# A change to a kernel

A Trainium2 kernel in raw Bass. Each change is traced through the code before it is run; then its result is given, and at the end why.

## The inputs

From the reference program:

~~~python
kernel_name = 'mk_vit_tower_postln_d2_tok_img256_r4_8ef08d'
~~~

The reference program's inputs, by name, type and shape:

~~~text
x: float32 [64, 1, 84, 84]
L0_tok_W: float32 [7, 64]
L0_tok_b: float32 [64]
L0_attn_Q: float32 [64, 64]
L0_attn_K: float32 [64, 64]
L0_attn_V: float32 [64, 64]
L0_ffn_Wr: float32 [64, 8]
L0_ffn_br: float32 [8]
L0_ffn_W1: float32 [8, 64, 64]
L0_ffn_b1: float32 [8, 64]
L0_ffn_g1: float32 [8, 64]
L0_ffn_be1: float32 [8, 64]
L0_ffn_m1: float32 [8, 64]
L0_ffn_v1: float32 [8, 64]
L0_ffn_W2: float32 [8, 64, 64]
L0_ffn_b2: float32 [8, 64]
L0_ffn_g2: float32 [8, 64]
L0_ffn_be2: float32 [8, 64]
L0_ffn_m2: float32 [8, 64]
L0_ffn_v2: float32 [8, 64]
L0_ffn_Wo: float32 [8, 64, 64]
L0_ffn_bo: float32 [8, 64]
L1_attn_E: float32 [64, 256]
L1_attn_Dx: float32 [256, 64]
L1_attn_Dy: float32 [256, 64]
L1_ffn_W_gat: float32 [64, 16]
L1_ffn_att_src: float32 [4, 4]
L1_ffn_att_dst: float32 [4, 4]
L1_ffn_b_gat: float32 [16]
L1_ffn_ln_gamma: float32 [16]
L1_ffn_ln_beta: float32 [16]
L1_ffn_W1: float32 [4, 64, 128]
L1_ffn_b1: float32 [4, 128]
L1_ffn_W2: float32 [4, 128, 64]
L1_ffn_b2: float32 [4, 64]
L1_ffn_edge_index: int32 [2, 262144]
~~~

## The kernel

This version passes the check below. Parts that the changes do not touch are left out, as marked.

~~~python
from contextlib import ExitStack
import numpy as np
import concourse.bass as bass
from concourse import mybir
ALU = mybir.AluOpType
ACT = mybir.ActivationFunctionType
F32 = mybir.dt.float32
BF16 = mybir.dt.bfloat16
I32 = mybir.dt.int32
AX_X = mybir.AxisListType.X
B, IMG = 64, 84
T, D = 64, 64
NTOK = B * T
P = 128
NC = NTOK // P
TILE = 512
NT = NTOK // TILE
CPT = TILE // P
# ... lines 19 to 89 left out
    def __init__(self, eng, sem, base=0):
        self.eng, self.sem, self.base, self.n = eng, sem, base, 0
# ... lines 92 to 108 left out
    st = ExitStack()
    st.sb = lambda name, shape, dt=F32: st.enter_context(nc.sbuf_tensor(name, shape, dt))
    st.sem = lambda name: new_semaphore(nc, G, name)
    return st
def new_semaphore(nc, G, name):
    G.semaphores.append(nc.alloc_semaphore(name=name))
# ... lines 115 to 119 left out
    G.semaphores = []
# ... lines 121 to 123 left out
    def __init__(self, st, name, x, out, sq, xc=None):
# ... lines 125 to 167 left out
class ToFeatures:
# ... lines 169 to 173 left out
    def tensor(self, pe, G):
        for k in range(NT):
            if self.per:
                pe.wait_ge(self.ready, k * CPT // LC + 1)
            for i in range(CPT):
                ins = pe.transpose(G.bank[k][0:D, i * P:(i + 1) * P], self.src[:, k * CPT + i, :], G.ident[:, :])
            ins.then_inc(self.turned, 1)
    def scalar(self, act, G):
        for k in range(0, NT, 2):
            act.wait_ge(self.turned, k + 1)
            act.copy(self.dst[:, k * TILE:(k + 1) * TILE], G.bank[k][0:D, :]).then_inc(self.kept_act, 1)
    def vector(self, dve, G):
        for k in range(1, NT, 2):
            dve.wait_ge(self.turned, k + 1)
            dve.tensor_copy(self.dst[:, k * TILE:(k + 1) * TILE], G.bank[k][0:D, :]).then_inc(self.kept_dve, 1)
    def wait(self, eng):
        eng.wait_ge(self.kept_act, NT // 2)
        eng.wait_ge(self.kept_dve, NT // 2)
def tokens_and_counts(nc, G, A):
    with stage(nc, G) as st:
# ... lines 194 to 210 left out
        zero = st.sb("zero_weights", [P, P], BF16)
# ... lines 212 to 242 left out
        with nc.Block() as block:
            @block.sync
            def _(sp):
# ... lines 246 to 252 left out
                sp.dma_start(G.ident[:, :], A["c_ident"]).then_inc(c_in, 16)
            @block.scalar
            def _(act):
# ... lines 256 to 261 left out
                act.copy(srcf[:, :], e_i[:, 0, :]).then_inc(float_s, 1)
                act.copy(dstf[:, :], e_i[:, 1, :]).then_inc(float_s, 1)
                act.wait_ge(lo_ready, 1)
                act.copy(lo[:, :], e_i[:, 1, :]).then_inc(float_s, 1)
                act.wait_ge(key_ready, 1)
                act.activation(G.keys[:, CAND:CAND + EW], srcf[:, :], ACT.Copy, bias=-1.0).then_inc(float_s, 1)
                for k in range(4):
                    act.wait_ge(wj_mm, k + 1)
                    act.copy(Wj[:, 8 * k:8 * k + 8, :], G.bank[4 + k][0:IMG, :]).then_inc(wj_kept, 1)
                for k in range(4):
                    act.wait_ge(rows_mm, k + 1)
                    act.copy(Y[:, :, 16 * k:16 * k + 16, :].rearrange("w v b i -> w b v i"),
# ... lines 274 to 304 left out
            def _(pe):
# ... lines 306 to 327 left out
                def count(u):
                    for e in range(W):
                        ins = pe.matmul(G.bank[0][:, 0:64], hot[u][:, :, e], hot[u][:, 64:P, e], start=False,
                                        stop=True, skip_group_check=True)
# ... lines 332 to 335 left out
                pe.matmul(G.bank[0][:, 0:64], zero[:, :], zero[:, 0:64], start=True, stop=True)
# ... lines 337 to 352 left out
            def _(dve):
                o = Steps(dve, own)
                dve.memset(zero[:, :], 0.0).then_inc(zero_s, 1)
# ... lines 356 to 412 left out
                    ins.then_inc(split_s, 1)
                dve.wait_ge(far_mm, 1)
                o.then(dve.tensor_copy(G.n_far[:, :], G.bank[1][:, 0:NC]))
def batch_rounds(G, eng):
    return (eng.value_load(G.rounds[0:1, 0:1], min_val=1, max_val=EW // 16),
            eng.value_load(G.batches[0:1, 0:1], min_val=1, max_val=EW // SORTED))
def scatter_round(G, A, pool, j, scat):
    for t in range(16 * j, 16 * j + 16):
        pool.indirect_dma_start(A["slots"], bass.IndirectOffsetOnAxis(ap=G.slot_idx[:, t:t + 1], axis=0),
                                G.slot_key[:, t:t + 1], None, bounds_check=NSLOT - 1,
                                oob_is_err=False).then_inc(scat, 16)
def scatter_last_batch(G, A, pool, scat, rounds):
    m, n = batch_rounds(G, pool)
    for j in rounds:
        with pool.If(m - n * RB > j - RB):
            scatter_round(G, A, pool, j, scat)
def wait_for_scatter(G, pool, scat, rounds):
    m, n = batch_rounds(G, pool)
    for j in rounds:
        with pool.If(m - n * RB > j - RB):
            if j == rounds[-1]:
                pool.wait_ge(scat, 256 * len(rounds))
            else:
                with pool.If(m - n * RB < j + 2 - RB):
                    pool.wait_ge(scat, 256 * (j - rounds[0] + 1))
def attention0_and_sort(nc, G, A):
    with stage(nc, G) as st:
        Qw = st.sb("q_w", [D, D])
        Kw = st.sb("k_w", [D, D])
        IV = st.sb("ident_v", [D, 2 * D])
        GT = st.sb("g_t", [D, D])
        Z = st.sb("z", [D, NTOK])
        HV = st.sb("h_and_v", [P, NC, 2 * D])
        other = st.sb("other_image", [P, P])
        S = st.sb("scores", [P, NC, P])
        ET = st.sb("probs_t", [P, NC, P])
        nmax = st.sb("neg_max", [P, NC])
        rmax = st.sb("row_max", [P, NC])
        rsum = st.sb("row_sum", [P, NC])
        rinv = st.sb("row_inv", [P, NC])
        R = st.sb("attn_sum", [P, NC, D])
        par_in = st.sem("attn0_params_in")
        g_mm = st.sem("g_mm")
        g_kept = st.sem("g_kept")
        z_mm, z_act, hv_mm, hv_act = st.sem("z_mm"), st.sem("z_kept"), st.sem("hv_mm"), st.sem("hv_kept")
        s_mm, s_max, s_neg, s_exp = st.sem("scores_mm"), st.sem("scores_max"), st.sem("scores_neg"), st.sem("probs")
        t_mm, t_act = st.sem("probs_turned"), st.sem("probs_t_kept")
        o_mm = st.sem("attn_out_mm")
        own_a = st.sem("attn0_dve_steps")
        rinv_s = st.sem("row_inv_ready")
        ln = LayerNorm(st, "ln0", R, G.tm, S[:, 0:NC // 2, :].rearrange("p c (u d) -> p (c u) d", u=2))
        tf = ToFeatures(st, "ln0_turn", G.tm, G.hT, ln.normed, True)
        iota = st.sb("bins_iota", [P, P], BF16)
        later_f = st.sb("later_f32", [P, P])
        later = st.sb("later", [P, P], BF16)
        upto = st.sb("upto", [P, P], BF16)
        zero = st.sb("zero_bf", [P, P], BF16)
        ones = st.sb("ones_bf", [P, P], BF16)
        none = st.sb("empty_slots", [P, PART])
        sk = st.sb("sorted_keys", [P, SORTED])
        k_i = st.sb("key_i", [P, SORTED], I32)
        full_i = st.sb("bin_raw_i", [P, SORTED], I32)
        bin_i = st.sb("bin_i", [P, SORTED], I32)
        loc_i = st.sb("loc_i", [P, SORTED], I32)
        pad = st.sb("pad_f", [P, SORTED])
        pad_i = st.sb("pad_i", [P, SORTED], I32)
        bin_f = st.sb("bin_f", [P, SORTED])
        bin_b = st.sb("bin_bf16", [P, SORTED], BF16)
        cont = st.sb("same_bin_as_before", [P, SORTED])
        pos = st.sb("place_in_run", [P, SORTED])
        rank = st.sb("rank_f", [P, SORTED])
        rank_i = st.sb("rank_i", [P, SORTED], I32)
        hot = st.sb("bin_one_hot", [P, SORTED, P], BF16)
        prod = st.sb("rank_prod", [P, 16, P], F32)
        tmax = st.sb("bin_max", [P, 1])
        tmx = st.sb("bin_max_all", [P, 1])
        p_i = st.sb("parts_i", [P, 1], I32)
        iota_s, c_in, none_s, none_in = st.sem("iota_s"), st.sem("later_in"), st.sem("empty_ready"), st.sem("emptied")
        tri_s, own0, own, hot_s = (st.sem("triangles"), st.sem("sort_dve_setup"), st.sem("sort_dve_steps"),
                                   st.sem("bin_one_hots"))
# ... lines 493 to 499 stand in the diff
        with nc.Block() as block:
            @block.gpsimd
            def _(pool):
                pool.iota(iota[:, :], [[1, P]], base=0, channel_multiplier=0,
                          allow_small_or_imprecise_dtypes=True).then_inc(iota_s, 1)
                pool.wait_ge(none_in, 16)
                m, n = batch_rounds(G, pool)
                with pool.Fori(0, n) as b:
                    pool.wait_ge(idx_s, b + 1)
                    pool.sem_inc(seen, 1)
                    with pool.If(n - b > 1):
                        for j in range(RB):
                            scatter_round(G, A, pool, j, scat)
                        pool.wait_ge(scat, b * (16 * SORTED) + 16 * SORTED)
                        pool.sem_inc(free, 1)
                pool.wait_ge(cnt_s, 1)
                pool.partition_all_reduce(tmx[:, :], tmax[:, :], P, bass.bass_isa.ReduceOp.max).then_inc(cmax_s, 1)
                scatter_last_batch(G, A, pool, scat_last, range(0, EARLY))
                wait_for_scatter(G, pool, scat_last, range(0, EARLY))
            @block.sync
            def _(sp):
                sp.dma_start(Qw[:, :], A["L0_attn_Q"]).then_inc(par_in, 16)
                sp.dma_start(Kw[:, :], A["L0_attn_K"]).then_inc(par_in, 16)
                sp.dma_start(IV[:, 0:D], A["c_ident"][0:D, 0:D]).then_inc(par_in, 16)
                sp.dma_start(IV[:, D:2 * D], A["L0_attn_VT"]).then_inc(par_in, 16)
                sp.dma_start(other[:, :], A["c_other"]).then_inc(par_in, 16)
                sp.dma_start(later_f[:, :], A["c_later"]).then_inc(c_in, 16)
                sp.wait_ge(none_s, 1)
                sp.dma_start(A["slots"].rearrange("(p s) o -> p (s o)", p=P)[:, 0:PART], none[:, :]).then_inc(none_in, 16)
                sp.wait_ge(none_in, 16)
            @block.tensor
            def _(pe):
                pe.wait_ge(par_in, 80)
                pe.matmul(G.bank[0][0:D, 0:D], Qw[:, :], Kw[:, :], start=True, stop=True).then_inc(g_mm, 1)
                pe.wait_ge(g_kept, 1)
                for k in range(NT):
                    pe.matmul(G.bank[k][0:D, :], GT[:, :], G.hT[:, k * TILE:(k + 1) * TILE],
                              start=True, stop=True).then_inc(z_mm, 1)
                for k in range(NT):
                    pe.wait_ge(z_act, k + 1)
                    for i in range(CPT):
                        c = slice((k * CPT + i) * P, (k * CPT + i + 1) * P)
                        ins = pe.matmul(G.bank[k][:, i * P:(i + 1) * P], Z[:, c], G.hT[:, c], start=True, stop=True)
                    ins.then_inc(s_mm, 1)
                for k in range(NT):
                    pe.wait_ge(s_max, (k + 1) * CPT)
                    for i in range(CPT):
                        c = k * CPT + i
# ... lines 548 to 567 stand in the diff
                    return pe.matmul(count, weights, x, start=start, stop=True, skip_group_check=True)
                add(zero[:, :], zero[:, :], start=True)
                m, n = batch_rounds(G, pe)
                with pe.Fori(0, n) as b:
                    def count_round(j):
                        pe.wait_ge(hot_s, b * RB + (j + 1))
                        for t in range(16 * j, 16 * j + 16):
                            add(later[:, :], hot[:, t, :])
                    for j in range(ALWAYS):
                        count_round(j)
                    for js in ASKED:
                        with pe.If(m - b * RB > js[0]):
                            for j in js:
                                count_round(j)
                    add(zero[:, :], zero[:, :]).then_inc(rank_mm, 1)
                    def total_rounds(js):
                        for t in range(16 * js[0], 16 * js[-1] + 16):
                            pe.matmul(total, ones[:, :], hot[:, t, :], start=False, stop=True, skip_group_check=True)
                    total_rounds(range(ALWAYS))
# ... lines 587 to 598 stand in the diff
                act.wait_ge(g_mm, 1)
                act.copy(GT[:, :], G.bank[0][0:D, 0:D]).then_inc(g_kept, 1)
                for k in range(NT):
                    act.wait_ge(z_mm, k + 1)
                    act.copy(Z[:, k * TILE:(k + 1) * TILE], G.bank[k][0:D, :]).then_inc(z_act, 1)
                for k in range(NT):
                    act.wait_ge(hv_mm, k + 1)
                    act.copy(HV[:, k * CPT:(k + 1) * CPT, :], G.bank[k][:, :]).then_inc(hv_act, 1)
                for k in range(NT):
                    act.wait_ge(s_neg, k + 1)
                    for c in range(k * CPT, (k + 1) * CPT):
                        act.activation(S[:, c, :], S[:, c, :], ACT.Exp, bias=nmax[:, c:c + 1],
# ... lines 611 to 617 stand in the diff
            def _(dve):
                dve.memset(none[:, :], -1.0).then_inc(none_s, 1)
                dve.memset(ones[:, :], 1.0)
                dve.memset(zero[:, :], 0.0).then_inc(tri_s, 1)
                f0 = Steps(dve, own0)
                dve.wait_ge(c_in, 16)
                dve.tensor_copy(later[:, :], later_f[:, :])
                dve.tensor_scalar(upto[:, :], later_f[:, :], -1.0, 1.0, ALU.mult, ALU.add).then_inc(tri_s, 1)
                f0.mark(dve.memset(cont[:, 0:1], 0.0))
                f0.wait()
                dve.wait_ge(iota_s, 1)
                m, n = batch_rounds(G, dve)
                wide = dve.value_load(G.wide[0:1, 0:1], min_val=0, max_val=1)
                def rounds_of(o, b, work):
                    for j in range(ALWAYS):
                        work(j)
                    o.wait()
                    dve.sem_inc(seen_dve, 1)
                    for js in ASKED:
                        at, j = o.n, js[0]
                        with dve.If(m - b * RB > j):
                            for i in js:
                                work(i)
                            o.wait()
                            dve.sem_inc(seen_dve, 1)
                        with dve.If(m - b * RB < j + 1):
                            dve.wait_ge(o.sem, o.base + at)
                            dve.sem_inc(o.sem, o.n - at)
                def sort_batch(o, b):
                    def sort_round(keys):
                        def work(j):
                            for h in range(2):
                                top = sk[:, 16 * j + 8 * h:16 * j + 8 * h + 8]
                                o.then(dve.max(top, keys))
                                dve.sem_inc(seen_dve, 1)
                                o.then(dve.match_replace(keys, top, keys, -1.0))
                                dve.sem_inc(seen_dve, 1)
                        return work
                    o.then(dve.memset(sk[:, :], -1.0))
                    dve.sem_inc(seen_dve, 1)
                    for is_wide, keys in ((0, cand), (1, both)):
                        at = o.n
                        with dve.If(wide > 0) if is_wide else dve.If(wide < 1):
                            rounds_of(o, b, sort_round(keys))
                        with dve.If(wide < 1) if is_wide else dve.If(wide > 0):
                            dve.wait_ge(o.sem, o.base + at)
                            dve.sem_inc(o.sem, o.n - at)
                    o.wait()
                sort_batch(f0, 0)
                oa = Steps(dve, own_a)
                dve.memset(G.ln_eps[:, :], LN_EPS)
                dve.wait_ge(par_in, 80)
                for k in range(NT):
                    dve.wait_ge(s_mm, k + 1)
                    for i in range(CPT):
                        c = k * CPT + i
                        ins = dve.tensor_tensor_reduce(out=S[:, c, :], in0=G.bank[k][:, i * P:(i + 1) * P],
                                                       in1=other[:, :], scale=1.0, scalar=-3e38, op0=ALU.add,
                                                       op1=ALU.max, accum_out=rmax[:, c:c + 1])
                        ins.then_inc(s_max, 1)
                    dve.wait_ge(s_max, (k + 1) * CPT)
                    dve.tensor_scalar(nmax[:, k * CPT:(k + 1) * CPT], rmax[:, k * CPT:(k + 1) * CPT], -1.0, None,
                                      ALU.mult).then_inc(s_neg, 1)
                with dve.Fori(0, n) as b:
                    o = Steps(dve, own, b * PER)
                    o.then(dve.memset(rank[:, :], 0.0))
                    o.mark(dve.tensor_scalar(pad[:, :], sk[:, :], 0.0, None, ALU.is_lt))
                    o.then(dve.tensor_copy(k_i[:, :], sk[:, :]))
                    o.then(dve.tensor_scalar(full_i[:, :], k_i[:, :], 17, None, ALU.arith_shift_right))
                    dve.wait_ge(sum_mm, b)
                    o.mark(dve.tensor_copy(bin_f[:, :], full_i[:, :]))
                    o.then(dve.tensor_copy(bin_b[:, :], full_i[:, :]))
                    dve.sem_inc(seen_dve, 1)
                    def one_hots(j):
                        c = slice(16 * j, 16 * j + 16)
                        o.then(dve.tensor_tensor(hot[:, c, :], iota[:, :].unsqueeze(1).to_broadcast([P, 16, P]),
                                                 bin_b[:, c].unsqueeze(2).to_broadcast([P, 16, P]), ALU.is_equal))
                        dve.sem_inc(hot_s, 1)
                    for j in range(ALWAYS):
                        one_hots(j)
                    dve.sem_inc(seen_dve, 1)
                    for js in ASKED:
                        here = o.n
                        with dve.If(m - b * RB > js[0]):
                            for j in js:
                                one_hots(j)
                            dve.sem_inc(seen_dve, 1)
# ... lines 705 to 725 left out
                    dve.sem_inc(seen_dve, 1)
# ... lines 727 to 735 left out
                    dve.sem_inc(read_s, 1)
# ... lines 737 to 741 left out
                    with dve.If(n - b > 1):
                        sort_batch(o, b + 1)
                        dve.sem_inc(seen_dve, 1)
# ... lines 745 to 749 left out
                dve.wait_ge(sum_mm, n)
                dve.tensor_tensor_reduce(out=prod[:, 0, :], in0=G.bank[7][:, 0:P], in1=G.ident[:, :], scale=1.0,
# ... lines 752 to 764 left out
                dve.wait_ge(s_exp, NC)
                oa.then(dve.reciprocal(rinv[:, :], rsum[:, :]))
                for k in range(4):
                    c = slice(8 * k, 8 * k + 8)
                    dve.wait_ge(o_mm, k + 1)
                    oa.then(dve.tensor_tensor(R[:, c, :], G.bank[k][:, :].rearrange("p (c d) -> p c d", d=D),
                                             rinv[:, c].unsqueeze(2).to_broadcast([P, 8, D]), ALU.mult))
                    oa.then(dve.tensor_tensor(R[:, c, :], R[:, c, :], HV[:, c, 0:D], ALU.add))
                ln.vector(dve)
                tf.vector(dve, G)
def experts0(nc, G, A):
    with stage(nc, G) as st:
# ... lines 777 to 806 left out
        l1_mm, l1_s, l2_mm, l2_s, gw_s, o_mm, o_s = (st.sem("e0_l1_mm"), st.sem("e0_l1_relu"), st.sem("e0_l2_mm"),
# ... lines 808 to 811 left out
        G.middle_written = st.sem("slots_written_1")
        NW = 6 + 2 * NPAIR
        with nc.Block() as block:
# ... lines 815 to 834 left out
            def _(pe):
# ... lines 836 to 841 left out
                pe.transpose(G.bank[6][0:EXP0, 0:P], gate[:, :], G.ident[:, :]).then_inc(gT_mm, 1)
# ... lines 843 to 860 left out
                def out(k):
# ... lines 862 to 864 left out
                    for i in range(CPT):
# ... lines 866 to 869 left out
                    ins.then_inc(o_mm, 1)
                N = NT * NPAIR
# ... lines 872 to 878 left out
                out(NT - 1)
                tf.tensor(pe, G)
            @block.scalar
            def _(act):
# ... lines 883 to 891 left out
                N = NT * NPAIR
# ... lines 893 to 909 left out
            def residual(dve, k):
                dve.wait_ge(o_mm, k + 1)
                c = slice(k * CPT, (k + 1) * CPT)
                dve.tensor_tensor(R[:, c, :], G.bank[4 + k % 2][:, 0:CPT * D].rearrange("p (c d) -> p c d", d=D),
                                  G.tm[:, c, :], ALU.add).then_inc(o_s, 1)
            @block.vector
            def _(dve):
# ... lines 917 to 940 left out
                for n in range(NT * NPAIR):
                    k, q = n // NPAIR, n % NPAIR
                    dve.wait_ge(l2_s, n + 1)
                    if q == 0 and k >= 2:
                        dve.wait_ge(o_mm, k - 1)
# ... lines 946 to 950 left out
                residual(dve, NT - 1)
                dve.wait_ge(o_s, NT)
# ... lines 953 to 957 left out
def sort_list(G, dve, o, rounds, seen=None):
# ... lines 959 to 971 left out
def attention1(nc, G, A):
    with stage(nc, G) as st:
# ... lines 974 to 979 left out
        CH = [NC, P]
# ... lines 981 to 986 left out
        total = st.sb("step_total", CH)
# ... lines 988 to 994 left out
        u_mm, u_s, sum_mm = st.sem("u_mm"), st.sem("u_relu"), st.sem("sum_mm")
# ... lines 996 to 1001 left out
        G.table_out = st.sem("table_out")
# ... lines 1003 to 1014 left out
        with nc.Block() as block:
# ... lines 1016 to 1038 left out
            def _(pe):
                pe.wait_ge(par_in, 64)
                pe.wait_ge(ones_s, 1)
                def sums(k):
                    pe.wait_ge(u_s, 2 * k + 2)
                    for c in range(k * CPT, (k + 1) * CPT):
# ... lines 1045 to 1049 left out
                for k in range(NT):
# ... lines 1051 to 1058 left out
                sums(NT - 1).then_inc(sum_mm, 1)
                pe.wait_ge(rate_s, 1)
                def spread(k):
                    for i in range(CPT):
                        c = k * CPT + i
                        ins = pe.matmul(G.bank[2 * (k % 2) + i // 2][:, (i % 2) * 2 * P:(i % 2 + 1) * 2 * P],
                                        G.ident[0:NC, c:c + 1].to_broadcast([NC, P]),
# ... lines 1066 to 1069 left out
                for k in range(NT):
# ... lines 1071 to 1073 left out
                    for i in range(CPT):
                        c = slice((k * CPT + i) * P, (k * CPT + i + 1) * P)
# ... lines 1076 to 1079 left out
                    if k + 2 < NT:
# ... lines 1081 to 1089 left out
                for k in range(NT):
# ... lines 1091 to 1119 left out
            def _(act):
                for n in range(2 * NT):
# ... lines 1122 to 1132 left out
            def _(dve):
# ... lines 1134 to 1150 left out
                dve.wait_ge(sum_mm, 1)
# ... lines 1152 to 1162 left out
                o.mark(dve.tensor_copy(by_image(total, 0, 1), by_image(u, 0, 1)))
                o.mark(dve.tensor_tensor(by_image(total, 1, T), by_image(grown, 0, T - 1), by_image(u, 1, T),
                                         ALU.add))
                o.wait()
                o.then(dve.tensor_scalar(total[:, :], total[:, :], L1_EPS, None, ALU.max))
                o.then(dve.reciprocal(rates[:, 0, :], total[:, :]))
# ... lines 1169 to 1171 left out
                def mask(k):
                    dve.wait_ge(st_mm, k + 1)
                    dve.tensor_tensor(SM[:, k * CPT:(k + 1) * CPT, :],
                                      G.bank[4 + k % 4][:, :].rearrange("p (c t) -> p c t", t=P),
                                      decay[:, :].unsqueeze(1).to_broadcast([P, CPT, P]), ALU.mult).then_inc(sm_s, 1)
                for k in range(NT):
# ... lines 1178 to 1194 left out
                mask(NT - 1)
# ... lines 1196 to 1202 left out
                for n in range(2 * NT):
# ... lines 1204 to 1279 left out
def graph_and_experts(nc, G, A):
    with stage(nc, G) as st:
        sb, sem = st.sb, st.sem
# ... lines 1283 to 1322 left out
        before = sb("expert_before", [P, 16])
# ... lines 1324 to 1329 left out
        gat, seen, seen_dve = sem("rows_gathered"), sem("pool_seen"), sem("dve_seen")
# ... lines 1331 to 1341 left out
        with nc.Block() as block:
# ... lines 1343 to 1385 left out
            def _(pe):
                pe.wait_ge(e_in, 80)
                pe.wait_ge(ones_s, 1)
                def layer2(k):
                    pe.wait_ge(gelu_s, EXP1 * (k + 1))
                    for h in range(2):
# ... lines 1392 to 1396 left out
                        for i in range(2):
                            for e in range(EXP1):
                                ins = pe.matmul(G.bank[6 + h][:, (i * EXP1 + e) * D:(i * EXP1 + e + 1) * D],
                                                HH[:, k % 2, e, (2 * h + i) * P:(2 * h + i + 1) * P], W2[:, e, :],
                                                start=False, stop=True, skip_group_check=True)
                        ins.then_inc(l2_mm, 1)
                for k in range(NT):
# ... lines 1404 to 1411 left out
                layer2(NT - 1)
            def keep_experts(act, k):
                for n in (2 * k, 2 * k + 1):
                    act.wait_ge(l2_mm, n + 1)
                    act.copy(G.xo[:, 2 * n:2 * n + 2, :], G.bank[6 + n % 2][:, :]).then_inc(x_s, 1)
            @block.scalar
            def _(act):
# ... lines 1419 to 1421 left out
                for n in range(NT * EXP1):
# ... lines 1423 to 1430 left out
                keep_experts(act, NT - 1)
# ... lines 1432 to 1444 left out
            def _(dve):
# ... lines 1446 to 1492 left out
                with dve.Fori(0, n) as k:
                    f = Steps(dve, own, k * PER)
                    with dve.If(k > 0):
                        r = Steps(dve, sort_s, k * RPP)
                        dve.wait_ge(list_in, 16 * k)
                        dve.sem_inc(seen_dve, 1)
                        sort_list(G, dve, r, range(PART // 8), seen_dve)
# ... lines 1500 to 1533 left out
                    dve.wait_ge(x_s, 2 * NT)
# ... lines 1535 to 1649 left out
def program(nc, A):
# ... lines 1651 to 1653 left out
    G = Shared()
    with stage(nc, G) as st:
        G.bank = [st.enter_context(nc.psum_tensor(f"bank{i}", [P, TILE], F32)) for i in range(8)]
        G.hT = st.sb("h_features", [D, NTOK])
        G.ident = st.sb("ident", [P, P])
        G.ln_eps = st.sb("ln_eps", [P, 1])
        G.rounds = st.sb("sort_rounds", [P, 1], I32)
        G.wide = st.sb("keys_are_left", [P, 1], I32)
        G.batches = st.sb("sort_batches", [P, 1], I32)
        G.slot_key = st.sb("slot_key", [P, SORTED])
        G.slot_idx = st.sb("slot_index", [P, SORTED], I32)
        G.passes = st.sb("graph_passes", [P, 1], I32)
        G.groups = st.sb("first_groups", [P, 1], I32)
        G.n_bin = st.sb("n_bin", [P, 1])
        G.n_far = st.sb("n_far", [P, NC])
        G.keys = st.sb("edge_keys_then_tokens", [P, CAND + EW])
        G.tm = G.keys[:, 0:NC * D].rearrange("p (c d) -> p c d", d=D)
        tokens_and_counts(nc, G, A)
        G.raw = st.sb("list_raw", [P, PART])
        G.sorted = st.sb("list_sorted", [P, PART])
        G.valid = st.sb("list_valid", [P, PART])
        G.key_i = st.sb("list_key_i", [P, PART], I32)
        G.place_i = st.sb("list_place_i", [P, PART], I32)
        G.src_i = st.sb("list_src_i", [P, PART], I32)
# ... lines 1678 to 1680 left out
        G.gathered = st.sb("gathered", [P, PART, ROW])
        G.tab = st.sb("node_rows_own", [P, NC, ROW])
        attention1(nc, G, A)
        graph_fill(nc, G, A)
        G.far = st.sb("far_row", [P, ROW])
        G.gates = st.sb("gates", [P, NC, EXP1])
        G.xo = st.sb("expert_out", [P, NC, EXP1 * D])
# ... lines 1688 to 1721 left out
~~~

## The check

Each version is built for the chip and then run in the instruction-level simulator with its race detector on. The run must end, and the outputs must be finite and agree with the reference within bounds. A version can fail by a data race, a semaphore race, a deadlock, NaN or inf, wrong values, a read of memory that it has not written, or a refusal by the build. The simulator fills memory that was never written with NaN and refuses most reads of bytes that still belong to an earlier tile.

## Change 1, to the kernel above

~~~diff
--- before.py
+++ after.py
@@ -493,7 +493,7 @@
         rank_mm, read_s, sum_mm = st.sem("rank_mm"), st.sem("ranks_read"), st.sem("totals_mm")
         idx_s, scat, free = st.sem("slot_index_ready"), st.sem("slots_written"), st.sem("slot_buffers_free")
         cnt_s, cmax_s, seen = st.sem("bin_counted"), st.sem("bin_max_ready"), st.sem("slot_index_seen")
-        seen_pe, seen_dve = st.sem("ranks_read_seen"), st.sem("sort_dve_seen")
+        seen_dve = st.sem("sort_dve_seen")
         PER = 512
         cand, both = G.keys[:, 0:CAND], G.keys[:, :]
         scat_last = st.sem("slots_written_0")
@@ -548,20 +548,8 @@
                         ins = pe.matmul(G.bank[k][:, i * P:(i + 1) * P], G.hT[:, c * P:(c + 1) * P], IV[:, :],
                                         start=True, stop=True)
                     ins.then_inc(hv_mm, 1)
-                for k in range(NT):
-                    pe.wait_ge(s_exp, (k + 1) * CPT)
-                    pe.wait_ge(hv_act, k + 1)
-                    for i in range(CPT):
-                        ins = pe.transpose(G.bank[k][:, i * P:(i + 1) * P], S[:, k * CPT + i, :], G.ident[:, :])
-                    ins.then_inc(t_mm, 1)
-                for k in range(4):
-                    pe.wait_ge(t_act, 2 * k + 2)
-                    for i in range(8):
-                        c = 8 * k + i
-                        ins = pe.matmul(G.bank[k][:, i * D:(i + 1) * D], ET[:, c, :], HV[:, c, D:2 * D],
-                                        start=True, stop=True)
-                    ins.then_inc(o_mm, 1)
                 pe.wait_ge(tri_s, 2)
+                pe.wait_ge(hv_act, NT)
                 count, total = G.bank[6][:, 0:P], G.bank[7][:, 0:P]
                 pe.matmul(total, zero[:, :], zero[:, :], start=True, stop=True)
                 def add(weights, x, start=False):
@@ -587,12 +575,25 @@
                     for js in ASKED:
                         with pe.If(m - b * RB > js[0]):
                             total_rounds(js)
-                    pe.wait_ge(read_s, b + 1)
-                    pe.sem_inc(seen_pe, 1)
                     with pe.If(n - b > 1):
+                        pe.wait_ge(read_s, b + 1)
                         for t in range(SORTED):
                             add(upto[:, :], hot[:, t, :])
                     add(zero[:, :], zero[:, :]).then_inc(sum_mm, 1)
+                for k in range(NT):
+                    pe.wait_ge(s_exp, (k + 1) * CPT)
+                    if k >= 6:
+                        pe.wait_ge(t_act, k - 5)
+                    for i in range(CPT):
+                        ins = pe.transpose(G.bank[k % 6][:, i * P:(i + 1) * P], S[:, k * CPT + i, :], G.ident[:, :])
+                    ins.then_inc(t_mm, 1)
+                for k in range(4):
+                    pe.wait_ge(t_act, NT)
+                    for i in range(8):
+                        c = 8 * k + i
+                        ins = pe.matmul(G.bank[k][:, i * D:(i + 1) * D], ET[:, c, :], HV[:, c, D:2 * D],
+                                        start=True, stop=True)
+                    ins.then_inc(o_mm, 1)
                 tf.tensor(pe, G)
             @block.scalar
             def _(act):
@@ -611,7 +612,7 @@
                                        accum_out=rsum[:, c:c + 1]).then_inc(s_exp, 1)
                 for k in range(NT):
                     act.wait_ge(t_mm, k + 1)
-                    act.copy(ET[:, k * CPT:(k + 1) * CPT, :], G.bank[k][:, :]).then_inc(t_act, 1)
+                    act.copy(ET[:, k * CPT:(k + 1) * CPT, :], G.bank[k % 6][:, :]).then_inc(t_act, 1)
                 ln.scalar(act, G.ln_eps[:, 0:1])
                 tf.scalar(act, G)
             @block.vector
~~~

### Trace

1. The hunks in order.
 - Hunk 1: drops the semaphore `seen_pe` ("ranks_read_seen") and keeps `seen_dve`.
 - Hunk 2: takes the two PE loops (transposes of `S` raising `t_mm`, output matmuls raising `o_mm`) from before the counting, and adds `pe.wait_ge(hv_act, NT)` there. Banks 6 and 7 hold `count` and `total`.
 - Hunk 3: in the counting `Fori`, removes `pe.sem_inc(seen_pe, 1)` and moves `pe.wait_ge(read_s, b + 1)` inside `with pe.If(n - b > 1)`. It puts the two loops after the `Fori`, the transposes now in banks `k % 6`, with a `t_act` wait for `k >= 6` and `t_act` at `NT` before the outputs.
 - Hunk 4: ACT copies `ET` from `G.bank[k % 6]`.
 Sizes: NTOK = 4096, NC = 32, NT = 8, CPT = 4.

2. Hunk 1: does a remaining line use `seen_pe`? The only printed use was the `sem_inc` that hunk 3 removes. The left-out parts of this function are mostly in `dve`; a use there cannot be seen, and nothing printed points to one. No buffer is touched.

3. Hunk 2, banks 6 and 7 at their first counting write. Before counting, PE wrote scores and then h-and-v products into all eight banks, and ACT copies each into `HV` with `.then_inc(hv_act, 1)`. `pe.wait_ge(hv_act, NT)` asks for 8, which all eight copies raise. The first write, `pe.matmul(total, zero, zero, start=True, ...)`, follows that wait, as does `add(zero, zero, start=True)` into bank 6. DVE's score reads of those banks precede the hv matmuls through `s_max` at `(k + 1) * CPT`. Banks 6 and 7 are free at that point.

4. Does the new order of work deadlock? PE in counting needs `hot_s`, raised by DVE after its score loop. That score loop needs `s_mm` 1..8, raised by PE before counting. ACT raises `hv_act` before it reaches `Exp`, and `Exp` needs `s_neg`, which DVE raises in the score loop. DVE's wait `dve.wait_ge(s_exp, NC)` comes after its own `Fori`, and s_exp reaches 32 from ACT without further PE work. ACT then waits on `t_mm`, which PE raises after counting. DVE's `o_mm` waits come last. PE in counting does not need anything DVE does after its `Fori`, so no cycle forms here.

5. Transposes with banks `k % 6`.
 - k = 0: `s_exp` at 4, bank 0; its HV copy is covered by `hv_act` 8.
 - k = 5: `s_exp` at 24, bank 5, also first use.
 - k = 6: bank 0 again, `t_act` at 1; ACT's copy k = 0 raises it. k = 7: bank 1, `t_act` at 2, raised by copy 1.
 - ACT at k reads `G.bank[k % 6]` after `t_mm` k + 1. Writer and reader name the same bank.
 Could copy 0 wait for transpose 6? It needs only `t_mm` 1, so the reuse is ordered and does not hang. Banks 6 and 7 are not touched, so DVE's read of bank 7 for the totals, after `sum_mm` n, is not overwritten by these transposes.

6. Output matmuls. All eight ET copies are done at `t_act` 8, so banks 0 to 3 hold nothing unread and `ET` is complete. `HV` was complete at `hv_act` 8. The last trip k = 3 writes columns for c = 24..31 into bank 3, 8 × 64 = 512 fp32, one bank. `tf.tensor` then reuses banks 0..7 behind `self.ready`, from the layer norm that DVE begins after reading the `R` products and bank 7.

7. `ln` borrows `S[:, 0:NC // 2, :]` as scratch. Can it overwrite probabilities before the transposes read them? DVE's `ln.vector` follows `o_mm` 4, and ACT's `ln.scalar` follows its copy after `t_mm` 8. Both follow the last transpose. That closes.

8. Hunk 3, the `read_s` wait. In one trip PE accumulates ranks into `count`, bank 6, and ends with `add(zero[:, :], zero[:, :]).then_inc(rank_mm, 1)`. `rank_mm` is the semaphore for the ranks being ready, and `read_s` is created as "ranks_read": `dve.sem_inc(read_s, 1)` marks the end of DVE's reading. Meanwhile PE runs `total_rounds` into bank 7. Formerly it then waited `read_s` b + 1 on every trip. Now that wait stands inside `pe.If(n - b > 1)`.

9. Trips by hand, n = 2.
 - b = 0: n - b = 2, the If is taken; PE waits `read_s` 1, adds the `upto` matmuls to bank 6, then `add(zero, zero).then_inc(sum_mm, 1)`. All follow the DVE reads.
 - b = 1: n - b = 1, the If is skipped. PE goes from the totals straight to `add(zero[:, :], zero[:, :]).then_inc(sum_mm, 1)`.
 With n = 1 (`min_val=1`) the only trip is of the second kind, and for any n the last trip is.

10. Is that last `add` harmless because its operands are zero? Its body is `pe.matmul(count, weights, x, start=start, ...)` with `count = G.bank[6][:, 0:P]`: a write to all 128 partitions and columns 0 to 127 of bank 6. Adding zero keeps values, yet it is still a PE write. The Trainium skill's PSUM page states that a TensorE write and a VectorE read of one bank and quadrant at the same time is a collision that the hardware does not arbitrate, even at different addresses.

11. Does something else order DVE's reads before it? Between `rank_mm` and this `add` PE performs only `total_rounds`, with no wait in it. `hot_s` waits come before `rank_mm`, hence before DVE can start reading the ranks. PE's own queue order says nothing about DVE. The DVE rank-reading lines (705 to 735) are partly left out, but the `rank_mm`/`read_s` handshake, the buffer `prod` (`rank_prod`, [P, 16, P]) and the fact that `count` is what `rank_mm` publishes place reads of bank 6 between the two. In time they would overlap: DVE must multiply rounds of 16 × 128 elements, while PE has only 128-column matmuls left.

12. Semaphore side: `read_s` now ends with one increment that nothing waits on. In a taken trip, the next increment of `read_s` needs the next `rank_mm`, which PE gives after its wait. So `read_s` at b + 1 is met by one increment, and the loss of `seen_pe` does not visibly spoil it.

13. Weighing. The moved softmax work is sound: the bank reuse closes on `t_act` k - 5 and no cycle appears. The unguarded `add` into bank 6 on the last batch exists for every n, and nothing printed orders it against DVE's rank reads. Its values would remain right, so the forecast is a detected data race on PSUM bank 6. The remaining doubt lies in the unprinted DVE lines.

Verdict before the run: it fails with a data race (chance of passing: 12 in 100).

### Result

The version failed with a data race.

~~~text
PsumBankConflict: PSUM bank conflict (core 0): PE WRITE(bank6) and the earlier DVE READ(bank6) both use PSUM bank 6, partitions 0-31, and nothing orders them: the earlier instruction is DVE instruction #1251 and engine PE is only synchronized with DVE instructions through #1147.
Prior Instruction I-5015 : DVE TENSOR_TENSOR_REDUCE out=[dt.float32@rank_prod_set+1792:[[2048, 128], [1, 128]], dt.float32@rank_f_set+46:[[256, 128], [1, 1]]] in=[dt.float32@bank6_set:[[512, 128], [1, 128]], dt.bfloat16@bin_one_hot_set+5888:[[32768, 128], [1, 128]], 0, 1] isa_opcode=174 verify=True op_name=TENSOR_TENSOR_REDUCE rd1_en=True subdim=0 shape=CustomDveShape.TTSS imm2=0.0 row=2 perf_max=0 stateful=False 
Current Instruction I-3967 :  PE Matmult out=[dt.float32@bank6_set:[[512, 128], [1, 128]]] in=[dt.bfloat16@zero_bf_set:[[128, 128], [1, 128]], dt.bfloat16@zero_bf_set:[[128, 128], [1, 128]]] start_tensor_calc=False stop_tensor_calc=True tile_size=(128, 128) tile_position=(0, 0)  update:S[totals_mm]++1
~~~

## Trying a fix

Steps 9 to 11 found it: I-3967 is the closing `add` (`totals_mm`), I-5015 DVE's #1251 reading `bank6`; PE is synchronized only through #1147. One repair is to put `read_s` at `b + 1` before that `add` on every trip; a wait directly there leaves the moved wait in place.

~~~diff
--- before.py
+++ after.py
@@ -580,4 +580,5 @@
                         for t in range(SORTED):
                             add(upto[:, :], hot[:, t, :])
+                    pe.wait_ge(read_s, b + 1)
                     add(zero[:, :], zero[:, :]).then_inc(sum_mm, 1)
                 for k in range(NT):
~~~

The closing `add` now follows `read_s` at `b + 1` whether or not the If is taken. DVE raises `read_s` in the body of its `Fori`, so the last trip supplies the count; on earlier trips the second wait is already met. The next increment follows PE's next `rank_mm`. Banks 0 to 5 close on `t_act`. The doubt is a fault hidden in left-out DVE lines or behind the dropped `seen_pe`. Chance of passing: 86 in 100.

The patched version passed the check.

The run confirms the order that the wait puts before the closing `add`, in the simulator only; the patched version was not run on a chip. The patch cures the fault and keeps the moved transposes and the dropped `seen_pe`. It gives up the skipped wait on the last trip: PE again holds its closing `add`, and now also the softmax work behind it, until DVE has read the ranks. That DVE raises `read_s` only after its reads of bank 6 rests on lines that are left out; the clean run agrees with it.

## Why change 1 failed

The rule that decides the case is in the message and on the Trainium skill's PSUM page: a TensorE write and a VectorE read of one bank and quadrant must be ordered, and a zero operand does not exempt the write. Before the change `pe.wait_ge(read_s, b + 1)` stood ahead of the `If`, so it covered every trip. That page says an overlap raises an error and mostly corrupts the read, so a chip is open to harm; not run.

The trace in hindsight. The forecast was right, and steps 9 to 11 decided it. Step 13's "Its values would remain right" holds only for the sum that the `add` leaves in bank 6: by the PSUM page a read that collides with the write mostly returns wrong data. Step 11 inferred the rank reads from names because the DVE lines are left out; the message's `rank_prod` and `rank_f` operands confirm them. The patched version keeps the transposes with `k % 6` and the `t_act` waits, so its pass agrees with steps 3 to 7, for the simulator only. Step 12's unwaited last `read_s` increment is gone: the patched version waits for it, so its pass tests only the dropped `seen_pe` of that step, and agrees with it.

To carry over. When a wait is moved inside a condition, trace the trip on which the condition is false and look for a later access to what the wait guarded that nothing else orders. In PSUM that is any access by another engine to the same bank and quadrant, including a marker matmul that only adds zero.
